# A change to a kernel

A Trainium2 kernel in raw Bass. Each change is traced through the code before it is run; then its result is given, and at the end why.

## The inputs

The reference program's inputs, by name, type and shape:

~~~text
L0_attn_x: float32 [1, 2048, 128]
L0_attn_wq: float32 [128, 128]
L0_attn_w_down: float32 [128, 64]
L0_attn_wk_up: float32 [64, 128]
L0_attn_wv_up: float32 [64, 128]
L0_attn_wo: float32 [128, 128]
L0_ffn_in_proj_w: float32 [384, 128]
L0_ffn_in_proj_b: float32 [384]
L0_ffn_out_proj_w: float32 [128, 128]
L0_ffn_out_proj_b: float32 [128]
L0_ffn_ln1_g: float32 [128]
L0_ffn_ln1_b: float32 [128]
L0_ffn_ln2_g: float32 [128]
L0_ffn_ln2_b: float32 [128]
L0_ffn_wg: float32 [128, 8]
L0_ffn_w1: float32 [8, 128, 512]
L0_ffn_b1: float32 [8, 512]
L0_ffn_w2: float32 [8, 512, 128]
L0_ffn_b2: float32 [8, 128]
~~~

## The kernel

This version passes the check below. Parts that the changes do not touch are left out, as marked.

~~~python
from contextlib import ExitStack
import numpy as np
import concourse.bass as bass
from concourse import mybir
from concourse.alu_op_type import AluOpType as ALU
ACT = mybir.ActivationFunctionType
AX = mybir.AxisListType.X
F32 = mybir.dt.float32
BF16 = mybir.dt.bfloat16
I32 = mybir.dt.int32
P = 128
D = 128
S = 2048
T = S // P
G = 4
GT = T // G
GW = GT * P
E = 8
FF = 512
FC = FF // P
CAP = S // E
H = 16
HD = D // H
NG = 4
GH = H // NG
PAGE = 32
PAGES = S // PAGE
EPS = 1e-5
SCALE = float(HD) ** -0.5
SAFE = 40.0
MASKED = -1e30
Q_PIECE = (2, 0, 0, 0, 1, 1)
K_PIECE = (0, 1, 0, 2, 0, 1)
HALF = P // 2
PAIRS = H // 2
SHIFT_ROW = len(Q_PIECE) * HD
MASK_ROW = SHIFT_ROW + 3
PER_TILE = P // PAGE
USED = MASK_ROW + GT * (PER_TILE - 1)
VW = HD + 1
VC = 32
assert USED <= HALF
def score_units(c):
    whole = [(0, 1), (2, 3)]
    units = []
    for j in range(GT * c):
        units.append([[[(h, j, GW * c, GW, 0)] for h in pair] for pair in whole])
    j, q = GT * c, GW * c
    units.append([[[(h, j, q, 4 * P, 0)] for h in pair] for pair in whole])
    units.append([[[(h, j + 1, q + P, 3 * P, 0), (h, j + 3, q + 3 * P, P, 3 * P)] for h in pair] for pair in whole])
    units.append([[[(h, j + 2, q + 2 * P, 2 * P, 0), (h + 2, j + 2, q + 2 * P, 2 * P, 2 * P)] for h in (0, 1)]])
    return units
BLOCKS = [(c, g) for c in range(G) for g in range(NG)]
GROUPS = [(k, group) for k, (c, _) in enumerate(BLOCKS) for group in score_units(c)]
UNITS = [(k, m, banks) for m, (k, group) in enumerate(GROUPS) for banks in group]
FIRST_UNIT = [min(n for n, unit in enumerate(UNITS) if unit[1] == m) for m in range(len(GROUPS))]
LAST_UNIT = [max(n for n, unit in enumerate(UNITS) if unit[1] == m) for m in range(len(GROUPS))]
LAST_GROUP = [max(m for m, group in enumerate(GROUPS) if group[0] == k) for k in range(len(BLOCKS))]
SLOTS = 3
PB = 8
OB = 2
LAG = 2
TE = GT * E
ORDER = (
# ... lines 65 to 85 left out
def steps(n, engine):
    return [(word[0], int(word[1:])) for word in ORDER[n][engine].split()]
def build(nc, a, out):
    with ExitStack() as ctx:
        def sb(name, shape, dt=F32):
            return ctx.enter_context(nc.sbuf_tensor(name, shape, dt))
        def sem(name):
            return ctx.enter_context(nc.semaphore(name))
        ps = ctx.enter_context(nc.psum_tensor("ps", [P, 8, 512], F32))
# ... lines 95 to 132 left out
        def rows(k):
            return arena[:, S * k:S * (k + 1)].rearrange("p (t d) -> p t d", d=D)
# ... lines 135 to 143 left out
        pexp = arena[:, 6144:14336].rearrange("p (b n) -> p b n", b=PB)
        rope = arena[:, 6144:10240].rearrange("p (b k n) -> p b k n", b=2, k=4)
        square = arena[:, 10240:12288].bitcast(BF16).rearrange("p (w n) -> p w n", w=2 * G)
        shift = arena[0:H, 9216:11264]
# ... lines 148 to 162 left out
        v_st = sb("v_st", [P, T, H, VW])
# ... lines 164 to 176 left out
        piece_dram = nc.dram_tensor("piece_dram", [2, len(Q_PIECE), HD, 2, PAIRS, S], BF16).ap()
        shift_dram = nc.dram_tensor("shift_dram", [H, S], F32).ap()
        row_dram = nc.dram_tensor("row_dram", [H, S], BF16).ap()
        shift3_dram = nc.dram_tensor("shift3_dram", [3, H, S], BF16).ap()
# ... lines 181 to 196 left out
        z_part, x_new = sem("z_part"), sem("x_new")
        proj_mm, rope_part, rotated, high_piece, rest_ready, mid_piece, low_piece = (sem(n) for n in
            ("proj_mm", "rope_part", "rotated", "high_piece", "rest_ready", "mid_piece", "low_piece"))
        v_mm, v_ready, v_ones, piece_out, o_clear = (sem(n) for n in ("v_mm", "v_ready", "v_ones", "piece_out", "o_clear"))
        max_in, max_mm, max_read, top_mm, top_ready, top_out = (sem(n) for n in
            ("max_in", "max_mm", "max_read", "top_mm", "top_ready", "top_out"))
        squared, norm_mm, bound, beyond_mm, flag_ready, true_shift = (sem(n) for n in
            ("squared", "norm_mm", "bound", "beyond_mm", "flag_ready", "true_shift"))
        row_out, shift_in, shift3_out, shift_out = (sem(n) for n in ("row_out", "shift_in", "shift3_out", "shift_out"))
        score_mm, exp_done, pv_done = sem("score_mm"), sem("exp_done"), sem("pv_done")
# ... lines 207 to 211 left out
        CHAIN, BIAS, MISC = 4, 6, 7
        def cols(g):
            return slice(GW * g, GW * (g + 1))
        def bank_tiles(b):
            return ps[:, b, :].rearrange("p (t d) -> p t d", d=D)
        def rows_of(v, n=GT):
            return v.unsqueeze(1).to_broadcast([P, n, D])
        def group(g):
            return slice(GT * g, GT * (g + 1))
        def by_head(w):
            return w.rearrange("p (pair two d) -> p d two pair", two=2, d=HD)
        def by_half(w):
            return w.rearrange("p (d two pair) -> p d two pair", two=2, d=HD)
        def normed_groups(kind):
            return {ROWS: 0, LN2: G - 1}.get(kind, G)
        SMALL, MHA, ROUTE, FOLD = 3, 6, 4, 2
        PACK_DMAS, SHIFT_DMAS = 4, 2
        STORE_DMAS = len(set(Q_PIECE))
        BOUNDS, BOUND_NORMS, BOUND_SHIFT = 7, 2, 5
        @block.sync
        def _(sp):
            def load_x(g):
                sp.dma_start(x_tm[:, group(g), :],
                             a["x"][cols(g), :].rearrange("(t p) d -> p t d", p=P)).then_inc(x_in[g], 16)
# ... lines 236 to 255 left out
            for i, dst in enumerate((cos, sin)):
                sp.dma_start(dst, a["rope"][i]).then_inc(rope_in, 16)
            sp.wait_ge(prep_mm, PREP_MM)
            sp.wait_ge(prep_dve, PREP_DVE)
# ... lines 260 to 263 left out
            def load_packed(from_pairs, pairs, where, done):
                for side in range(2):
                    for half in range(2):
                        src = piece_dram[side, :, :, half, from_pairs, where].rearrange("b d p n -> (b d) p n")
                        sp.dma_start(packed[HALF * half:HALF * half + SHIFT_ROW, side, pairs, where], src).then_inc(done, 16)
            def load_shift_row(g):
                sp.wait_ge(row_out, 16 * (g + 1))
                if g == 0:
                    sp.wait_ge(template_in, 16 * 2 * 2)
                for half in range(2):
                    at = HALF * half + SHIFT_ROW
                    sp.dma_start(packed[at:at + 1, 0, :, cols(g)],
                                 row_dram[PAIRS * half:PAIRS * (half + 1), cols(g)].unsqueeze(0)).then_inc(packed_in[g], 16)
# ... lines 277 to 293 left out
            beyond_safe = sp.value_load(flag[0:1, 0:1], min_val=0, max_val=H)
            with sp.If(beyond_safe > 0):
                for g in range(G):
                    sp.wait_ge(packed_in[g], 16 * (PACK_DMAS + SHIFT_DMAS))
                for half in range(2):
                    at = HALF * half + SHIFT_ROW
                    none = a["template"][0, 0:1].bitcast(BF16).unsqueeze(1).to_broadcast([1, GH // 2, S])
                    sp.dma_start(packed[at:at + 1, 0, 0:GH // 2, :], none).then_inc(max_in, 16)
                sp.sem_inc(top_out, 16)
                with sp.Fori(0, NG) as g:
                    sp.wait_ge(top_mm, g + 1)
                    load_packed(bass.ds(g * (GH // 2), GH // 2), slice(0, GH // 2), slice(0, S), max_in)
                    sp.wait_ge(top_ready, g + 2)
                    dst = shift_dram[bass.ds(g * GH, GH), :].rearrange("h (t p) -> (h t) p", p=P)
                    sp.dma_start(dst, topT[:, :]).then_inc(top_out, 16)
                sp.wait_ge(top_out, 16 + 16 * NG)
                for half in range(2):
                    sp.dma_start(shift[PAIRS * half:PAIRS * (half + 1), :],
                                 shift_dram.rearrange("(p two) n -> two p n", two=2)[half]).then_inc(shift_in, 16)
                sp.wait_ge(top_mm, 1 + NG)
                load_packed(slice(0, GH // 2), slice(0, GH // 2), slice(0, S), max_in)
                sp.wait_ge(max_in, 16 * (SHIFT_DMAS + PACK_DMAS * (NG + 1)))
                sp.wait_ge(true_shift, 4)
                sp.dma_start(shift3_dram.rearrange("k h n -> h k n"), shift3).then_inc(shift3_out, 16)
                sp.wait_ge(shift3_out, 16)
                for half in range(2):
                    at = HALF * half + SHIFT_ROW
                    sp.dma_start(packed[at:at + 3, 0, :, :],
                                 shift3_dram[:, PAIRS * half:PAIRS * (half + 1), :]).then_inc(shift_out, 16)
                sp.wait_ge(shift_out, 16 * 2)
            for g in range(G):
                sp.wait_ge(x_new, 2 * G + g + 1)
                sp.dma_start(out[cols(g), :].rearrange("(t p) d -> p t d", p=P),
                             x_tm[:, GT * g:GT * (g + 1), :]).then_inc(stored, 16)
            sp.wait_ge(stored, 16 * G)
        @block.gpsimd
        def _(pool):
            def ln_rsqrt(kind, n, g):
                t, q, with_offset = group(g), G * n + g, g < normed_groups(kind)
                pool.wait_ge(ln_stats[kind], q + 1)
                pool.tensor_scalar(var_eps[:, t], mv[:, t, 1], EPS, None, ALU.add).then_inc(ln_var[kind], 1)
                if with_offset:
                    pool.tensor_scalar(neg_mean[:, t], mv[:, t, 0], -1.0, None, ALU.mult).then_inc(ln_offset[kind], 1)
                pool.wait_ge(ln_var[kind], q + 1)
                pool.tensor_tensor(rstd[:, t], var_eps[:, t], neg_half[:], ALU.pow).then_inc(ln_rstd[kind], 1)
                if with_offset:
                    pool.wait_ge(ln_rstd[kind], q + 1)
                    pool.wait_ge(ln_offset[kind], 2 * (normed_groups(kind) * n + g) + 1)
                    pool.tensor_tensor(offset[:, t], neg_mean[:, t], rstd[:, t], ALU.mult).then_inc(ln_offset[kind], 1)
            pool.memset(neg_half[:], -0.5).then_inc(prep_pool, 1)
            pool.wait_ge(prep_pool, 1)
            def feed_forward(n):
                for step, g in steps(n, "pool"):
                    if step == "X":
                        ln_rsqrt(ROWS, n, g)
                    elif step == "P":
                        ln_rsqrt(LN1, n, g)
                    elif step == "Z":
                        ln_rsqrt(LN2, n, g)
                    elif step == "F" and n == 0:
                        ln_rsqrt(ATTN, n, g)
                    elif step == "D":
                        pool.wait_ge(const_in, 16 * SMALL)
                        pool.tensor_scalar(lnb[:], lnb[:], 0.5, None, ALU.mult).then_inc(prep_pool, 1)
                        pool.wait_ge(prep_pool, 2)
                    elif step == "B":
                        pool.wait_ge(x_new if n else x_in[g], G + g + 1 if n else 16)
                        pool.tensor_tensor(xb[:, group(g), :], x_tm[:, group(g), :], rows_of(lnb[:, 1, :]),
                                           ALU.add).then_inc(xb_ready, 1)
                    elif step == "E":
                        t, k = g, T * n + g
                        pool.wait_ge(pair_ready, k + 1)
                        if t >= 2:
                            pool.wait_ge(z_ready, k - 1)
                        q = quad[:, t % 2, :]
                        pool.tensor_tensor(q, pair[:, t % 2, 0:2 * D], pair[:, t % 2, 2 * D:4 * D],
                                           ALU.add).then_inc(quad_ready, 1)
                        pool.wait_ge(quad_ready, 2 * k + 1)
                        pool.tensor_tensor(q[:, 0:D], q[:, 0:D], q[:, D:2 * D], ALU.add).then_inc(quad_ready, 1)
                        pool.wait_ge(quad_ready, 2 * k + 2)
                        if t % GT == 0:
                            pool.wait_ge(bias_read, G * n + t // GT + 1)
                        pool.tensor_tensor(y[:, t, :], q[:, 0:D], base[:, t, :], ALU.add).then_inc(z_ready, 1)
            feed_forward(0)
            pool.memset(v_st[:, :, :, HD:VW], 1.0).then_inc(v_ones, 1)
            for w in range(2 * G):
                pool.wait_ge(rope_part, 2 * w + 2)
                if w >= 2:
                    pool.wait_ge(rest_ready, w - 1)
                    pool.wait_ge(squared, w - 1)
                pool.tensor_tensor(rope[:, w % 2, 2, :], rope[:, w % 2, 0, :], rope[:, w % 2, 1, :],
                                   ALU.add).then_inc(rotated, 1)
            feed_forward(1)
        @block.scalar
        def _(act):
            def normalise(kind, n, g, src, dst):
                act.wait_ge(ln_offset[kind], 2 * (normed_groups(kind) * n + g) + 2)
                for t in range(GT * g, GT * (g + 1)):
                    ins = nc.scalar.activation(dst[:, t, :], src[:, t, :], ACT.Identity,
                                               bias=offset[:, t:t + 1], scale=rstd[:, t:t + 1])
                ins.then_inc(normed[kind], 1)
            def copy_turned(kind, n, g, bank, dst):
                act.wait_ge(turned[kind], G * n + g + 1)
                nc.scalar.activation(dst[:, cols(g)], ps[:, bank, :], ACT.Copy).then_inc(copied[kind], 1)
            def feed_forward(n):
                for step, g in steps(n, "act"):
                    q, bank = G * n + g, CHAIN + g % 2
                    if step == "U":
                        copy_turned(OUT, 0, g, g % 2, oT)
                    elif step == "A":
                        copy_turned(ROWS, n, g, bank, xT)
                    elif step == "M":
                        normalise(LN1, n, g, y, y)
                    elif step == "C":
                        act.wait_ge(route_in, 16 * ROUTE)
                        act.wait_ge(turned[Y1], q + 1)
                        nc.scalar.activation(y1T[:, cols(g)], ps[:, bank, :], ACT.Identity,
                                             bias=g1c[:, 1:2], scale=g1c[:, 0:1]).then_inc(copied[Y1], 1)
                    elif step == "L":
                        act.wait_ge(logit_sub, q + 1)
                        nc.scalar.activation(expo[:, group(g), :], logit[:, group(g), :], ACT.Exp).then_inc(exp_ready, 1)
                    elif step == "D":
                        act.wait_ge(prep_mm, 4 + g)
                        nc.scalar.activation(w12[:, 512 * g:512 * (g + 1)], ps[:, g, :], ACT.Copy).then_inc(prep_act, 1)
                    elif step == "K":
                        act.wait_ge(coef_mm, q + 1)
                        nc.scalar.activation(coefT[:, g, :], ps[0:TE, MISC, P * (2 + g % 2):P * (3 + g % 2)],
                                             ACT.Copy).then_inc(coefT_ready, 1)
                    elif step == "B":
                        act.wait_ge(bias_mm, q + 1)
                        nc.scalar.activation(base[:, group(g), :], bank_tiles(BIAS), ACT.Copy).then_inc(bias_read, 1)
                    elif step == "E":
                        t, k = g, T * n + g
                        act.wait_ge(high_mm, k + 1)
                        act.wait_ge(coef_ready, G * n + t // GT + 1)
                        if t >= 2:
                            act.wait_ge(pair_ready, k - 1)
                        for e in range(E // 2, E):
                            cut = slice(D * (e - E // 2), D * (e - E // 2 + 1))
                            ins = nc.scalar.activation(prod[:, t % 2, cut], ps[:, t % 2, cut], ACT.Copy,
                                                       scale=coef[:, t, e:e + 1])
                        ins.then_inc(high_ready, 1)
                    elif step == "V":
                        normalise(LN2, n, g, y, y)
                    elif step == "S":
                        normalise(ATTN, n, g, x_tm, xn)
                    elif step == "T":
                        copy_turned(ATTN, n, g, bank, xT)
            feed_forward(0)
            def take_values(g):
                act.wait_ge(v_mm, g + 1)
                nc.scalar.activation(v_st[:, group(g), :, 0:HD],
                                     ps[:, 4 * (g % 2) + 1, :].rearrange("p (t h d) -> p t h d", h=H, d=HD),
                                     ACT.Copy).then_inc(v_ready, 1)
            for w in range(2 * G + 1):
                if w < 2 * G:
                    act.wait_ge(rotated, w + 1)
                    nc.scalar.activation(piece[:, w % 2, 0, cols(w // 2)], rope[:, w % 2, 2, :],
                                         ACT.Copy).then_inc(high_piece, 1)
                    nc.scalar.activation(square[:, w, :], rope[:, w % 2, 2, :], ACT.Square).then_inc(squared, 1)
                if w >= 1:
                    act.wait_ge(rest_ready, w)
                    nc.scalar.activation(piece[:, (w - 1) % 2, 1, cols((w - 1) // 2)], rope[:, (w - 1) % 2, 3, :],
                                         ACT.Copy).then_inc(mid_piece, 1)
                if w >= 2 and w % 2 == 0:
                    take_values(w // 2 - 1)
            for n in range(len(UNITS)):
                act.wait_ge(score_mm, n + 1)
                if n >= PB:
                    act.wait_ge(pv_done, UNITS[n - PB][1] + 1)
                at = 2 * (n % SLOTS)
                nc.scalar.activation(pexp[:, n % PB, :], ps[:, at:at + 2, :].rearrange("p b n -> p (b n)"), ACT.Exp,
                                     scale=SCALE).then_inc(exp_done, 1)
            feed_forward(1)
        @block.vector
        def _(dve):
            def ln_stats_of(kind, n, g, src):
                for t in range(GT * g, GT * (g + 1)):
                    ins = dve.bn_stats(stats[:, t, :], src[:, t, :])
                ins.then_inc(ln_part[kind], 1)
                dve.wait_ge(ln_part[kind], G * n + g + 1)
                for t in range(GT * g, GT * (g + 1)):
                    ins = dve.bn_aggr(mv[:, t, :], stats[:, t, :])
                ins.then_inc(ln_stats[kind], 1)
            def by_expert(bank_cols, g):
                return ps[:, MISC, bank_cols + TE * g:bank_cols + TE * (g + 1)].rearrange("p (t e) -> p t e", e=E)
            def over_experts(v, g):
                return v[:, group(g)].unsqueeze(2).to_broadcast([P, GT, E])
            def feed_forward(n):
                for step, g in steps(n, "dve"):
                    q, tt = G * n + g, group(g)
                    if step == "O":
                        dve.wait_ge(out_mm, g + 1)
                        dve.tensor_tensor(x_tm[:, tt, :], x_tm[:, tt, :], bank_tiles(2 + g % 2), ALU.add).then_inc(x_new, 1)
                    elif step == "X":
                        dve.wait_ge(x_new if n else x_in[g], G + g + 1 if n else 16)
                        ln_stats_of(ROWS, n, g, x_tm)
                    elif step == "W":
                        dve.wait_ge(mha_in, 16 * MHA)
                        dve.tensor_copy(bv_rep, bv.to_broadcast([P, D])).then_inc(prep_dve, 1)
                        dve.wait_ge(prep_mm, 2)
                        dve.tensor_tensor(w_mha[:], ps[:, BIAS, 0:D], ident[:], ALU.add).then_inc(prep_dve, 1)
                        dve.tensor_tensor(b_mha[:], ps[:, BIAS, D:2 * D], ob_rep, ALU.add).then_inc(prep_dve, 1)
                        dve.wait_ge(prep_mm, 3)
                        dve.tensor_copy(w_mha[:], ps[:, BIAS, 2 * D:3 * D]).then_inc(prep_dve, 1)
                    elif step == "P":
# ... lines 500 to 503 left out
                        for t in range(GT * g, GT * (g + 1)):
                            ins = dve.scalar_tensor_tensor(y[:, t, :], ps[:, CHAIN + g % 2, D * (t % GT):D * (t % GT + 1)],
                                                           rstd[:, t:t + 1], b_mha[:], ALU.mult, ALU.add)
                        ins.then_inc(mha_read, 1)
                        dve.wait_ge(mha_read, q + 1)
# ... lines 509 to 515 left out
                    elif step == "R":
                        if n == 0:
                            dve.wait_ge(route_in, 16 * ROUTE)
                        dve.wait_ge(exp_ready, q + 1)
                        dve.tensor_reduce(row_sum[:, tt], expo[:, tt, :], AX, ALU.add).then_inc(route, 1)
                        dve.scalar_tensor_tensor(ranked[:, tt, :], expo[:, tt, :], 1.0, rank[:, tt, :],
                                                 ALU.is_ge, ALU.mult).then_inc(route, 1)
# ... lines 523 to 534 left out
                                                 ALU.is_le, ALU.mult).then_inc(kept, 1)
                        dve.wait_ge(kept, q + 1)
                        dve.tensor_tensor(coef[:, tt, :], pick[:, tt, :], over_experts(gate, g), ALU.mult).then_inc(coef_ready, 1)
                        dve.wait_ge(coef_ready, q + 1)
                    elif step == "D":
                        dve.wait_ge(fold_in, 16 * FOLD)
                        dve.wait_ge(prep_mm, 6)
                        dve.tensor_tensor(b12_cols, ps[:, 2, 0:E].unsqueeze(1).to_broadcast([P, GT, E]),
                                          b2_t.unsqueeze(1).to_broadcast([P, GT, E]), ALU.add).then_inc(prep_dve, 1)
                    elif step == "H":
                        dve.wait_ge(prep_mm, 7)
                        dve.wait_ge(const_in, 16 * SMALL)
                        dve.tensor_tensor(b12_big[:], ps[0:TE, 2, P:2 * P].unsqueeze(1).to_broadcast([TE, GT, D]),
                                          tile_is[:].unsqueeze(2).to_broadcast([TE, GT, D]), ALU.mult).then_inc(prep_dve, 1)
                        dve.wait_ge(prep_mm, 8)
                        dve.tensor_copy(by_half(wkv[:, 0, :]), by_head(ps[:, 3, 0:D]))
                        dve.tensor_copy(wkv[:, 1, :], ps[:, 3, D:2 * D]).then_inc(prep_dve, 1)
                    elif step == "E":
                        t, k = g, T * n + g
                        dve.wait_ge(low_mm, k + 1)
                        dve.wait_ge(high_ready, k + 1)
                        if t >= 2:
                            dve.wait_ge(quad_ready, 2 * (k - 2) + 1)
                        for e in range(E // 2):
                            ins = dve.scalar_tensor_tensor(pair[:, t % 2, D * e:D * (e + 1)],
                                                           ps[:, 2 + t % 2, D * e:D * (e + 1)], coef[:, t, e:e + 1],
                                                           prod[:, t % 2, D * e:D * (e + 1)], ALU.mult, ALU.add)
                        ins.then_inc(pair_ready, 1)
                    elif step == "Z":
                        dve.wait_ge(z_ready, T * n + GT * (g + 1))
                        ln_stats_of(LN2, n, g, y)
                    elif step == "F":
                        if g < G - 1:
                            dve.wait_ge(normed[LN2], (G - 1) * n + g + 1)
                            dve.tensor_tensor(y[:, tt, :], y[:, tt, :], rows_of(lnb[:, 0, :]), ALU.mult).then_inc(z_part, 1)
                            dve.wait_ge(z_part, q + 1)
                            dve.wait_ge(xb_ready, q + 1)
                            dve.tensor_tensor(x_tm[:, tt, :], y[:, tt, :], xb[:, tt, :], ALU.add).then_inc(x_new, 1)
                        else:
                            dve.wait_ge(ln_stats[LN2], q + 1)
                            for t in range(GT * g, GT * (g + 1)):
                                ins = dve.scalar_tensor_tensor(y[:, t, :], y[:, t, :], mv[:, t, 0:1], lnb[:, 0, :],
                                                               ALU.subtract, ALU.mult)
                            ins.then_inc(z_part, 1)
                            dve.wait_ge(z_part, q + 1)
                            dve.wait_ge(ln_rstd[LN2], q + 1)
                            dve.wait_ge(xb_ready, q + 1)
                            for t in range(GT * g, GT * (g + 1)):
                                ins = dve.scalar_tensor_tensor(x_tm[:, t, :], y[:, t, :], rstd[:, t:t + 1], xb[:, t, :],
                                                               ALU.mult, ALU.add)
                            ins.then_inc(x_new, 1)
                        if n == 0:
                            dve.wait_ge(x_new, g + 1)
                            ln_stats_of(ATTN, n, g, x_tm)
            feed_forward(0)
            dve.wait_ge(att_in, 16 * 5)
            dve.tensor_copy(by_half(wq[:]), by_head(wqo[:, 0, :])).then_inc(prep_dve, 1)
            dve.wait_ge(prep_dve, PREP_DVE + 1)
            for k, w in enumerate((wq[:], wkv[:, 0, :])):
                even_odd = w.rearrange("p (n two head) -> p n two head", two=2, head=H)
                to = wsw[:, k, :].rearrange("p (n two head) -> p n two head", two=2, head=H)
                dve.tensor_scalar(to[:, :, 0, :], even_odd[:, :, 1, :], -1.0, None, ALU.mult).then_inc(prep_dve, 1)
                dve.tensor_copy(to[:, :, 1, :], even_odd[:, :, 0, :]).then_inc(prep_dve, 1)
            dve.wait_ge(rope_in, 16 * 2)
            dve.memset(bound_k[:, 0:1], 0.0)
            dve.memset(worst[:, 0:1], 0.0)
            def bound_rows(g):
                at = BOUNDS * g
                norms = [ps[0:H, 4 * (g % 2) + 2 * side, :] for side in range(2)]
                for side in range(2):
                    dve.wait_ge(norm_mm, 2 * g + side + 1)
                    dve.tensor_reduce(longest[:, side, g:g + 1], norms[side], AX, ALU.max).then_inc(bound, 1)
                dve.wait_ge(bound, at + 2)
                dve.tensor_tensor(bound_k[:, g + 1:g + 2], bound_k[:, g:g + 1], longest[:, 1, g:g + 1], ALU.max).then_inc(bound, 1)
                dve.wait_ge(bound, at + 3)
                dve.tensor_scalar(line[:, g:g + 1], bound_k[:, g + 1:g + 2], -0.51, None, ALU.mult).then_inc(bound, 1)
                dve.wait_ge(bound, at + 4)
                dve.tensor_scalar(shift_row[:, cols(g)], norms[0], -0.51, line[:, g:g + 1], ALU.mult, ALU.add).then_inc(bound, 1)
                dve.tensor_tensor(bound_qk[:, g:g + 1], longest[:, 0, g:g + 1], bound_k[:, g + 1:g + 2], ALU.add).then_inc(bound, 1)
                dve.wait_ge(bound, at + 6)
                dve.tensor_tensor(worst[:, g + 1:g + 2], worst[:, g:g + 1], bound_qk[:, g:g + 1], ALU.max).then_inc(bound, 1)
            for w in range(2 * G + 2):
                if w < 2 * G:
                    g, side = w // 2, w % 2
                    dve.wait_ge(proj_mm, w + 1)
                    if w >= 2:
                        dve.wait_ge(rotated, w - 1)
                    for k, table in enumerate((cos, sin)):
                        dve.tensor_tensor(rope[:, w % 2, k, :], ps[:, 4 * (g % 2) + 2 * side + k, :],
                                          table[:, cols(g)], ALU.mult).then_inc(rope_part, 1)
                if 1 <= w <= 2 * G:
                    v = w - 1
                    dve.wait_ge(high_piece, v + 1)
                    if v >= 2:
                        dve.wait_ge(low_piece, v - 1)
                    dve.tensor_tensor(rope[:, v % 2, 3, :], rope[:, v % 2, 2, :], piece[:, v % 2, 0, cols(v // 2)],
                                      ALU.subtract).then_inc(rest_ready, 1)
                if w >= 2:
                    v = w - 2
                    dve.wait_ge(mid_piece, v + 1)
                    dve.tensor_tensor(piece[:, v % 2, 2, cols(v // 2)], rope[:, v % 2, 3, :],
                                      piece[:, v % 2, 1, cols(v // 2)], ALU.subtract).then_inc(low_piece, 1)
                if w >= 3 and w % 2 == 1:
                    bound_rows((w - 3) // 2)
            dve.wait_ge(bound, BOUNDS * G)
            dve.tensor_scalar(beyond[:, 0:1], worst[:, G:G + 1], 2 * SAFE / SCALE, None, ALU.is_le).then_inc(bound, 1)
            dve.wait_ge(bound, BOUNDS * G + 1)
            dve.tensor_scalar(beyond[:, 1:2], beyond[:, 0:1], -1.0, 1.0, ALU.mult, ALU.add).then_inc(bound, 1)
            dve.wait_ge(beyond_mm, 1)
            dve.tensor_scalar(flag[:], ps[0:1, 0, 0:1], -2.0, None, ALU.mult).then_inc(flag_ready, 1)
            dve.wait_ge(flag_ready, 1)
            beyond_safe = dve.value_load(flag[0:1, 0:1], min_val=0, max_val=H)
            with dve.If(beyond_safe > 0):
                dve.memset(top[:, GH * T:P], 0.0).then_inc(max_read, 2)
                dve.sem_inc(top_ready, 1)
                with dve.Fori(0, NG) as gg:
                    for m in range(GH * T):
                        t = m % T
                        dve.wait_ge(max_mm, gg * (GH * T) + m + 1)
                        flat = ps[:, 4 * (m % 2):4 * (m % 2) + 4, :].rearrange("p b n -> p (b n)")
                        dve.tensor_reduce(top[:, m:m + 1], flat[:, 0:P * (t + 1)], AX, ALU.max).then_inc(max_read, 1)
                    dve.wait_ge(top_mm, gg + 2)
                    dve.wait_ge(top_out, gg * 16 + 16)
                    dve.tensor_scalar(topT[:], ps[0:GH * T, 0, 0:P], -1.0, None, ALU.mult).then_inc(top_ready, 1)
                dve.wait_ge(shift_in, 16 * 2)
                dve.tensor_copy(shift3[:, 0, :], shift).then_inc(true_shift, 1)
                dve.wait_ge(true_shift, 1)
                dve.tensor_tensor(shift_rest, shift, shift3[:, 0, :], ALU.subtract).then_inc(true_shift, 1)
                dve.wait_ge(true_shift, 2)
                dve.tensor_copy(shift3[:, 1, :], shift_rest).then_inc(true_shift, 1)
                dve.wait_ge(true_shift, 3)
                dve.tensor_tensor(shift3[:, 2, :], shift_rest, shift3[:, 1, :], ALU.subtract).then_inc(true_shift, 1)
                dve.wait_ge(true_shift, 4)
            dve.memset(ps[:, 6:8, :], 0.0).then_inc(o_clear, 1)
            for k, (c, g) in enumerate(BLOCKS):
                b = k % OB
                dve.wait_ge(pv_done, LAST_GROUP[k] + 1)
                dve.tensor_copy(o_sb[:, b, :], ps[:, 6 + b, :]).then_inc(o_copied, 1)
                dve.wait_ge(o_turned, k + 1)
                turned_o = ps[:, 6 + b, :].rearrange("p (t h v) -> p t h v", h=GH, v=VC)
                dve.reciprocal(den[:, b, :, :], turned_o[:, :, :, HD]).then_inc(den_ready, 1)
                dve.wait_ge(den_ready, k + 1)
                dst = attn_tm[:, group(c), GH * HD * g:GH * HD * (g + 1)]
                dve.tensor_tensor(dst.rearrange("p t (h d) -> p t h d", d=HD), turned_o[:, :, :, 0:HD],
                                  den[:, b, :, :].unsqueeze(3).to_broadcast([P, GT, GH, HD]),
                                  ALU.mult).then_inc(o_read, 1)
            feed_forward(1)
        @block.tensor
        def _(pe):
            def turn(kind, g, src):
                for k in range(GT):
                    ins = pe.transpose(ps[:, CHAIN + g % 2, P * k:P * (k + 1)], src[:, GT * g + k, :], ident[:])
                ins.then_inc(turned[kind], 1)
            def by_tile(bank, g, lhs, rhs, done):
                for k in range(GT):
                    n = P * (GT * g + k)
                    ins = pe.matmul(ps[:, bank, D * k:D * (k + 1)], lhs[:, n:n + P], rhs, start=True, stop=True)
                ins.then_inc(done, 1)
            misc_read = {"L": logit_sub, "R": kept, "K": coefT_ready}
            misc_steps = [(step, G * n + g) for n in range(2) for step, g in steps(n, "pe") if step in misc_read]
            def misc_free(step, q):
                at = misc_steps.index((step, q))
                if at:
                    last, of = misc_steps[at - 1]
                    pe.wait_ge(misc_read[last], of + 1)
            def feed_forward(n):
                for step, g in steps(n, "pe"):
                    q, bank = G * n + g, CHAIN + g % 2
                    if step in misc_read:
                        misc_free(step, q)
                    if step == "W":
                        pe.wait_ge(mha_in, 16 * MHA)
                        pe.matmul(ps[:, BIAS, 0:D], wv, woT, start=True, stop=True).then_inc(prep_mm, 1)
                        pe.wait_ge(prep_dve, 1)
                        pe.matmul(ps[:, BIAS, D:2 * D], bv_rep, woT, start=True, stop=True).then_inc(prep_mm, 1)
                        pe.wait_ge(prep_dve, 3)
# ... lines 711 to 816 left out
            def project(g):
                pe.wait_ge(copied[ATTN], g + 1 if g == 0 else G)
                if g >= 2:
                    pe.wait_ge(bound, BOUNDS * (g - 2) + BOUND_SHIFT)
                    pe.wait_ge(v_ready, g - 1)
                    pe.wait_ge(rope_part, 4 * (g - 2) + 4)
                for side in range(2):
                    for k, lhs in enumerate(((wq[:], wsw[:, 0, :]), (wkv[:, 0, :], wsw[:, 1, :]))[side]):
                        ins = pe.matmul(ps[:, 4 * (g % 2) + 2 * side + k, :], lhs, xT[:, cols(g)], start=True, stop=True)
                    ins.then_inc(proj_mm, 1)
            def norms_and_values(g):
                for side in range(2):
                    pe.wait_ge(squared, 2 * g + side + 1)
                    pe.wait_ge(rope_part, 4 * g + 2 * side + 2)
                    pe.matmul(ps[0:H, 4 * (g % 2) + 2 * side, :], head_of[:], square[:, 2 * g + side, :],
                              start=True, stop=True).then_inc(norm_mm, 1)
                by_tile(4 * (g % 2) + 1, g, xT, wkv[:, 1, :], v_mm)
            for g in range(G + 1):
                if g < G:
                    project(g)
                if g >= 1:
                    norms_and_values(g - 1)
            pe.wait_ge(v_ready, G)
            pe.wait_ge(bound, BOUNDS * G + 2)
            pe.matmul(ps[0:1, 0, 0:1], beyond[:, 1:2], neg_half[0:H, 0:1], start=True, stop=True).then_inc(beyond_mm, 1)
            pe.wait_ge(flag_ready, 1)
            beyond_safe = pe.value_load(flag[0:1, 0:1], min_val=0, max_val=H)
            with pe.If(beyond_safe > 0):
                pe.sem_inc(top_mm, 1)
                with pe.Fori(0, NG) as gg:
                    pe.wait_ge(max_in, gg * (16 * PACK_DMAS) + 16 * (SHIFT_DMAS + PACK_DMAS))
                    pe.wait_ge(top_ready, gg + 1)
                    for m in range(GH * T):
                        h, t = m // T, m % T
                        pe.wait_ge(max_read, gg * (GH * T) + m + 1)
                        rows = slice(HALF * (h % 2), HALF * (h % 2) + SHIFT_ROW)
                        masked = slice(HALF * (h % 2), HALF * (h % 2) + USED)
                        for n in range(0, P * t, 512):
                            w = min(512, P * t - n)
                            pe.matmul(ps[:, 4 * (m % 2) + n // 512, 0:w], packed[rows, 0, h // 2, P * t:P * (t + 1)],
                                      packed[rows, 1, h // 2, n:n + w], start=True, stop=True,
                                      tile_position=(HALF * (h % 2), 0))
                        ins = pe.matmul(ps[:, 4 * (m % 2) + t // GT, P * (t % GT):P * (t % GT + 1)],
                                        packed[masked, 0, h // 2, P * t:P * (t + 1)],
                                        packed[masked, 1, h // 2, P * t:P * (t + 1)], start=True, stop=True,
                                        tile_position=(HALF * (h % 2), 0))
                        ins.then_inc(max_mm, 1)
                    pe.wait_ge(max_read, gg * (GH * T) + GH * T + 2)
                    pe.transpose(ps[:, 0, 0:P], top[:], ident[:]).then_inc(top_mm, 1)
                pe.wait_ge(top_ready, 1 + NG)
                pe.wait_ge(shift_out, 16 * 2)
            def scores(n):
                k, _, banks = UNITS[n]
                c, g = BLOCKS[k]
                if n == 0 or UNITS[n - 1][0] != k and g == 0:
                    pe.wait_ge(packed_in[c], 16 * (PACK_DMAS + SHIFT_DMAS))
                if n >= SLOTS:
                    pe.wait_ge(exp_done, n - SLOTS + 1)
                for i in range(len(banks[0])):
                    for b in range(2):
                        h, j, q, w, col = banks[b][i]
                        rows = slice(HALF * b, HALF * b + (USED if j >= GT * c else MASK_ROW))
                        pair = (GH * g + h) // 2
                        ins = pe.matmul(ps[:, 2 * (n % SLOTS) + b, col:col + w], packed[rows, 1, pair, P * j:P * (j + 1)],
                                        packed[rows, 0, pair, q:q + w], start=True, stop=True,
                                        tile_position=(HALF * b, 0))
                ins.then_inc(score_mm, 1)
            def values(m):
                k, group_units = GROUPS[m]
                c, g = BLOCKS[k]
                first = m == 0 or GROUPS[m - 1][0] != k
                pe.wait_ge(exp_done, LAST_UNIT[m] + 1)
                if first and k >= OB:
                    pe.wait_ge(o_read, k - OB + 1)
                pieces = [(FIRST_UNIT[m] + u, b, block) for u, banks in enumerate(group_units)
                          for b in range(2) for block in banks[b]]
                for n, b, (h, j, q, w, col) in sorted(pieces, key=lambda x: (x[2][1], x[2][0])):
                    ins = pe.matmul(ps[32 * h:32 * h + VW, 6 + k % OB, q - GW * c:q - GW * c + w],
                                    v_st[:, j, GH * g + h, :], pexp[:, n % PB, 512 * b + col:512 * b + col + w],
                                    start=(j == 0), stop=(j == GT * c + 2), tile_position=(0, 32 * h), skip_group_check=True)
                ins.then_inc(pv_done, 1)
            def turn_output(k):
                pe.wait_ge(o_copied, k + 1)
                for j in range(GT):
                    ins = pe.transpose(ps[:, 6 + k % OB, P * j:P * (j + 1)], o_sb[:, k % OB, P * j:P * (j + 1)], ident[:])
                ins.then_inc(o_turned, 1)
            pe.wait_ge(o_clear, 1)
            turning = {min(LAST_GROUP[k] + LAG, len(GROUPS) - 1): k for k in range(len(BLOCKS))}
            done = 0
            for m in range(len(GROUPS)):
                while done < min(LAST_UNIT[m] + SLOTS, len(UNITS)):
                    scores(done)
                    done += 1
                values(m)
                if m in turning:
                    turn_output(turning[m])
            pe.wait_ge(o_read, len(BLOCKS))
            feed_forward(1)
PREP_MM, PREP_DVE = 8, 7
def bf16_bits(x):
    return (x.astype(np.float32).view(np.uint32) >> 16).astype(np.uint16)
def constants():
    inv = 1.0 / 10000.0 ** (np.arange(0, HD, 2, dtype=np.float32) / HD)
    ang = np.outer(np.arange(S, dtype=np.float32), inv)
    rope = np.stack([np.cos(ang), np.sin(ang)]).astype(np.float32)
    rope = np.repeat(rope.transpose(0, 2, 1), 2 * H, axis=1)
    te = np.arange(P)
    tile, page = np.arange(S) // P % GT, np.arange(S) % P // PAGE
    q_side = np.zeros((USED - SHIFT_ROW, S))
    k_side = np.zeros((USED - SHIFT_ROW, S))
    k_side[0:3] = 1
    for i in range(GT):
        for r in range(1, PER_TILE):
            at = MASK_ROW - SHIFT_ROW + i * (PER_TILE - 1) + r - 1
            q_side[at] = (tile == i) & (page < r)
            k_side[at] = np.where((tile == i) & (page == r), MASKED, 0.0)
    return {
        "ident": np.eye(P, dtype=np.float32),
        "centre": (np.eye(P) - 1.0 / D).astype(np.float32),
        "tri": bf16_bits(np.stack([np.triu(np.ones((P, P))), np.ones((P, P))], axis=1)),
        "tile_is": (te[:TE, None] // E == np.arange(GT)[None, :]).astype(np.float32),
        "rank": np.tile(E - np.arange(E, dtype=np.float32), T),
        "head_of": bf16_bits(te[:, None] % H == np.arange(H)[None, :]),
        "rope": rope,
        "template": bf16_bits(np.stack([q_side, k_side])),
    }
def kernel(**inputs):
    import concourse.bacc as _bacc
    from concourse.bass_utils import run_bass_kernel_spmd as _run
    v = {k: np.asarray(x) for k, x in inputs.items()}
    arrays = {
        "x": v["L0_attn_x"].reshape(S, D),
        "wv": v["L0_ffn_in_proj_w"][2 * D:3 * D], "bv": v["L0_ffn_in_proj_b"][2 * D:3 * D].reshape(D, 1),
        "woT": v["L0_ffn_out_proj_w"].T, "ob": v["L0_ffn_out_proj_b"],
        "g1c": np.stack([v["L0_ffn_ln1_g"], v["L0_ffn_ln1_b"]], axis=1),
        "lnb": np.stack([v["L0_ffn_ln2_g"], v["L0_ffn_ln2_b"]]),
        "wg": v["L0_ffn_wg"], "w1T": v["L0_ffn_w1"].transpose(0, 2, 1), "w2": v["L0_ffn_w2"],
        "b1_t": v["L0_ffn_b1"].reshape(E, P, FC).transpose(1, 2, 0), "b2_t": v["L0_ffn_b2"].T,
        "wq": v["L0_attn_wq"], "wo": v["L0_attn_wo"], "w_downT": v["L0_attn_w_down"].T,
        "wk_up": v["L0_attn_wk_up"], "wv_up": v["L0_attn_wv_up"],
    }
    arrays.update(constants())
    arrays = {k: np.ascontiguousarray(x) for k, x in arrays.items()}
    nc = _bacc.Bacc("TRN2", target_bir_lowering=False, num_devices=1)
    a = {k: nc.dram_tensor(f"in_{k}", x.shape, mybir.dt.from_np(x.dtype), kind="ExternalInput").ap()
         for k, x in arrays.items()}
    out = nc.dram_tensor("out_rows", (S, D), F32, kind="ExternalOutput").ap()
    build(nc, a, out)
    r = _run(nc, [{f"in_{k}": x for k, x in arrays.items()}], core_ids=[0])
    return r.results[0]["out_rows"].reshape(1, S, D)
~~~

## The check

Each version is built for the chip and then run in the instruction-level simulator with its race detector on. The run must end, and the outputs must be finite and agree with the reference within bounds. A version can fail by a data race, a semaphore race, a deadlock, NaN or inf, wrong values, a read of memory that it has not written, or a refusal by the build. The simulator fills memory that was never written with NaN and refuses most reads of bytes that still belong to an earlier tile.

## Change 1, to the kernel above

~~~diff
--- before.py
+++ after.py
@@ -376,13 +376,6 @@
                         pool.tensor_tensor(y[:, t, :], q[:, 0:D], base[:, t, :], ALU.add).then_inc(z_ready, 1)
             feed_forward(0)
             pool.memset(v_st[:, :, :, HD:VW], 1.0).then_inc(v_ones, 1)
-            for w in range(2 * G):
-                pool.wait_ge(rope_part, 2 * w + 2)
-                if w >= 2:
-                    pool.wait_ge(rest_ready, w - 1)
-                    pool.wait_ge(squared, w - 1)
-                pool.tensor_tensor(rope[:, w % 2, 2, :], rope[:, w % 2, 0, :], rope[:, w % 2, 1, :],
-                                   ALU.add).then_inc(rotated, 1)
             feed_forward(1)
         @block.scalar
         def _(act):
@@ -617,11 +610,15 @@
                 if w < 2 * G:
                     g, side = w // 2, w % 2
                     dve.wait_ge(proj_mm, w + 1)
-                    if w >= 2:
-                        dve.wait_ge(rotated, w - 1)
                     for k, table in enumerate((cos, sin)):
                         dve.tensor_tensor(rope[:, w % 2, k, :], ps[:, 4 * (g % 2) + 2 * side + k, :],
                                           table[:, cols(g)], ALU.mult).then_inc(rope_part, 1)
+                    dve.wait_ge(rope_part, 2 * w + 2)
+                    if w >= 2:
+                        dve.wait_ge(rest_ready, w - 1)
+                        dve.wait_ge(squared, w - 1)
+                    dve.tensor_tensor(rope[:, w % 2, 2, :], rope[:, w % 2, 0, :], rope[:, w % 2, 1, :],
+                                      ALU.add).then_inc(rotated, 1)
                 if 1 <= w <= 2 * G:
                     v = w - 1
                     dve.wait_ge(high_piece, v + 1)
~~~

### Trace

**Step 1. The diff.**
- Hunk 1 removes GpSimd's loop over `w`: the add into `rope[:, w % 2, 2, :]`, its `rotated` increment, and the waits on `rope_part`, `rest_ready` and `squared`.
- Hunk 2 drops `dve.wait_ge(rotated, w - 1)` in front of the two products into `rope[:, w % 2, 0:2, :]`. It puts the add on VectorE behind those products, with the three waits from hunk 1. No PSUM bank, shape or allocation changes.

**Step 2. Operands of the moved add.** `rope` is `arena[:, 6144:10240]`, 4096 elements as b=2, k=4, n=512. All three operands are SBUF on partitions 0 to 127, so both inputs start in the same quadrant and the add is not the first instruction of the VectorE hang pattern. The instruction is legal on VectorE.

**Step 3. Read after write on slots 0 and 1.** Each trip increments `rope_part` twice. `dve.wait_ge(rope_part, 2 * w + 2)` asks for 2 at w=0, 10 at w=4 and 16 at w=7, exactly the count after that trip's two products. VectorE is the only incrementer, and it issues no later product before the wait passes. The add reads written bytes.

**Step 4. Write after read on slot 2.** The add of trip w overwrites `rope[:, w % 2, 2, :]`, last filled at w-2. Its readers are ScalarE's Copy (`high_piece`), ScalarE's Square (`squared`) and VectorE's subtract (`rest_ready`).
- `squared >= w - 1` is the Square of trip w-2.
- `rest_ready >= w - 1` is the subtract with v = w-2, issued by VectorE in trip w-1. At w=2 it needs 1, made in trip 1; at w=7 it needs 6, made in trip 6.
- That subtract stood behind `wait_ge(high_piece, v + 1)`, which covers the Copy and also the earlier add, since the Copy waited on `rotated >= v + 1`.

Slot 2 is ordered.

**Step 5. Write after read on slots 0 and 1: is it still ordered without `wait_ge(rotated, w - 1)`?** The products of trip w overwrite the bytes that add(w-2) reads. Both are now on VectorE. The Trainium skill, "VectorE: DVE Perf Modes", warns that consecutive instructions on this engine are not fenced by the drain, so a semaphore chain is sought rather than queue order.
- w=2: trip 1 ran `dve.wait_ge(high_piece, 1)` with v=0. `high_piece` reaches 1 on completion of ScalarE's Copy at w=0, behind `act.wait_ge(rotated, 1)`, which add(0) raises on completion. VectorE passes that wait before issuing the products of trip 2.
- w=5: trip 4 waited `high_piece >= 4`; ScalarE's Copy at w=3 waited `rotated >= 4`, which is add(3).
- w=7: trip 6 waited `high_piece >= 6`, implying `rotated >= 6`, which is add(5).

In general trip w-1 waits `high_piece >= w - 1`, which implies `rotated >= w - 1`. The removed wait is implied through ScalarE.

**Step 6. Can the new waits close a cycle with ScalarE?** ScalarE's trip w: wait `rotated >= w + 1`, Copy, Square, wait `rest_ready >= w`, mid piece, and at even w >= 2 `take_values(w // 2 - 1)` with `v_mm >= w // 2`.
- VectorE's trip w makes add(w) first. It needs `squared >= w - 1` from ScalarE's trip w-2, whose opening needs add(w-2) and the end of ScalarE's trip w-3.
- It then waits `high_piece >= w` (ScalarE trip w-1), raises `rest_ready` to w, and waits `mid_piece >= w - 1`, made in ScalarE's trip w-1 after `rest_ready >= w - 1` from VectorE's trip w-1.

Every need points to an earlier trip, provided `take_values` does not block, which depends on TensorE.

**Step 7. Through TensorE.** Its order is project(0), project(1), norms(0), project(2), norms(1), project(3), norms(2), norms(3).
- norms(0) needs `squared >= 2`, `rope_part >= 4`: VectorE trips 0 and 1 (`proj_mm` 1, 2) and ScalarE trips 0 and 1. It gives `norm_mm` 2 and `v_mm` 1.
- VectorE trip 2: `proj_mm >= 3` from project(1); `rest_ready >= 1`, `squared >= 1` hold; add(2). ScalarE trip 2 waits `rest_ready >= 2` (VectorE trip 2), then `v_mm >= 1`, available.
- VectorE trip 3: add(3) needs `squared >= 2`; `high_piece >= 3` and `mid_piece >= 2` come from ScalarE trip 2; `bound_rows(0)` needs `norm_mm >= 2`. `bound` passes 5.
- project(2) needs `bound >= 5`, `v_ready >= 1`, `rope_part >= 4`: all met, so `proj_mm` reaches 6. VectorE trip 4 needs 5, `squared >= 3`, then `high_piece >= 4` (ScalarE trip 3, after add(3) and `take_values(0)`).
- norms(1) needs `squared >= 4` (ScalarE trip 3), `rope_part >= 8`; it feeds `take_values(1)` in ScalarE trip 4 and `bound_rows(1)` in VectorE trip 5.
- project(3) needs `bound >= 12` from trip 5, `v_ready >= 2`, `rope_part >= 8`. VectorE trip 6 needs `proj_mm >= 7`, and trip 5 needs nothing from project(3).
- norms(2) needs `squared >= 6`; `bound_rows(2)` in trip 7 follows. norms(3) needs `squared >= 8` from ScalarE trip 7, after add(7), which comes early in VectorE trip 7. `bound_rows(3)` is in trip 9.

The schedule runs to the end of the loop with `rotated` at 8.

**Step 8. First writes to aliased bytes.** `rope` shares `arena` with other views. Add(0) and add(1) write slot 2 after `rope_part >= 2` and `>= 4`, the same waits as before. GpSimd's program order also placed them after its `feed_forward(0)`. Did that carry an order that is now lost? GpSimd's last writes there signal `z_ready`, `xb_ready`, `ln_rstd` and `ln_offset`; VectorE's printed steps "Z" and "F" wait on the first two and on `ln_rstd[LN2]`. The ATTN statistics feed ScalarE's "S" and "T" steps and so `copied[ATTN]`, which `project` waits on before `proj_mm` rises. Some of the other arena views and `ORDER` are in lines left out.

**Step 9. GpSimd's `feed_forward(1)` without the loop in front.** It formerly began only after `rope_part >= 16`. Its printed steps each carry a wait: "X" on `ln_stats[ROWS] >= G + g + 1`, "B" on `x_new >= G + g + 1`, "P" and "Z" on `ln_stats`, "E" on `pair_ready >= T + t + 1`. All are raised by VectorE's own `feed_forward(1)`, after attention. "D" writes `lnb` behind `const_in` only; its wait `prep_pool >= 2` counts one memset plus one halving, which fits a single run, and the pass it belongs to is set by the unprinted `ORDER`. The printed steps lose no order.

**Step 10. The `v_ones` memset.** It used to precede the adds in GpSimd's queue. Could the reader of `v_st[..., HD:VW]` have leaned on `rotated`? The memset carries its own `then_inc(v_ones, 1)`, and no GpSimd wait stood between it and add(0). The wait on `v_ones` is not among the printed lines, so nothing printed shows a lost edge; this is the one place that stays open.

**Step 11. Semaphores and values.** `rotated` has one incrementer, in order, and ScalarE is now its only printed waiter. The thresholds on `rest_ready` and `squared` are unchanged and count single-engine increments. Both engines compute this add in fp32.

**Step 12. Weighing.** No printed access loses its order, no cycle forms, and operands are legal. The riskiest new access is the product into `rope[:, w % 2, k, :]` over what add(w-2) read; `dve.wait_ge(high_piece, v + 1)` in trip w-1 closes it through `act.wait_ge(rotated, w + 1)`. A residual race could only sit in unprinted lines. The forecast is a pass.

Verdict before the run: it passes the check (chance of passing: 90 in 100).

### Result

The version failed with a data race.

~~~text
RaceCondition: Single-core race (core 0)
READ(v_st) without proper synchronization with prior op WRITE(v_st) which is Pool instruction #114, but this READ is only synchronized with Pool instructions through #113.
Prior Instruction I-497 :  PL Memset out=[dt.float32@v_st_set+8:[[2304, 128], [9, 256]]] mode=Const constant=1065353216  update:S[v_ones]++1
Current Instruction I-4194 :  PE Matmult wait:S[exp_done]>=2 out=[dt.float32@ps_set+3072:[[4096, 9], [1, 512]]] in=[dt.float32@arena_set+6144:[[14336, 128], [1, 512]], dt.float32@v_st_set:[[2304, 128], [1, 9]]] start_tensor_calc=True stop_tensor_calc=False tile_size=(128, 32) tile_position=(0, 0) 
~~~

## Trying a fix

Step 10 asked about this edge but left it open. Pool instruction #114 (I-497) is the memset of `v_st[:, :, :, HD:VW]`; the reader is the PE matmul I-4194, the first one of `values(0)`, whose nine `v_st` columns include that ninth one. Its wait `exp_done >= 2` and `pe.wait_ge(v_ready, G)` cover ScalarE's work, not the memset; PE is ordered only behind Pool #113. Before, Pool's adds followed the memset, and their `rotated` reached PE through ScalarE's `squared`. Hunk 1, by removing that loop, cut the path: `rotated` now comes from VectorE. The repair must put the memset's completion before PE's first read. One `v_ones` wait beside `o_clear`, ahead of all `values` calls, does so and leaves the add on VectorE. No other printed access shows the same slip.

~~~diff
--- before.py
+++ after.py
@@ -899,4 +899,5 @@
                 ins.then_inc(o_turned, 1)
             pe.wait_ge(o_clear, 1)
+            pe.wait_ge(v_ones, 1)
             turning = {min(LAST_GROUP[k] + LAG, len(GROUPS) - 1): k for k in range(len(BLOCKS))}
             done = 0
~~~

The memset raises `v_ones` once on completion, and PE now waits for 1 before every `values` call, so all reads of the ones column are ordered. No cycle appears: the memset follows only GpSimd's `feed_forward(0)`, which needs nothing from attention. GpSimd's `feed_forward(1)` is tied to VectorE's work after attention by its own printed waits. The remaining risk is a second lost order in left-out lines, hidden by this stop; a pass is likely. Chance of passing: 93 in 100.

The patched version passed the check.

The run confirms that ordering the memset before PE's reads ends the race; the patched version was not run on a chip. The patch cures the fault and keeps the add on VectorE. It also holds the first `scores` behind the memset, though `values` alone reads `v_st`. "tied to VectorE's work after attention by its own printed waits" leaves out step "D", which waits on `const_in`; which pass runs it is set by `ORDER`, in lines left out.

## Why change 1 failed

The message shows the rule for this pair: a read on another engine of what a compute instruction wrote must be synchronized with that instruction, or with a later compute instruction or drain in its engine's stream, and an earlier position does not count. Before the change, Pool's later adds carried the memset's position to TensorE; no printed wait names `v_ones`.

The Trainium skill, "Trainium Architecture — The Big Picture", states that engines synchronize only through semaphores, so the edge is missing on a chip too: a late memset would leave stale bytes in the column that feeds `den`. The long stretch of work between the two likely hides it (not run).

The trace in hindsight. Step 10 asked the right question, "Could the reader of `v_st[..., HD:VW]` have leaned on `rotated`?", and left it open with "nothing printed shows a lost edge". It assumed that a semaphore with an increment also has a waiter, for which the printed code gave no ground. The printed lines did show that the only printed path was cut: `values` itself waits on `exp_done` and `o_read`, no printed wait of TensorE names `v_ones`, and every printed path from the memset to `values` began at Pool's `rotated` increment. That no left-out line holds another path was shown by the run.

"no GpSimd wait stood between it and add(0)" is false: `pool.wait_ge(rope_part, 2 * w + 2)` stood there, though it orders nothing about the memset. Step 12's "No printed access loses its order" and "A residual race could only sit in unprinted lines" are false; writer and reader are both printed. Step 1 listed the waits removed but not what the `rotated` increment vouched for. The counts in steps 3 to 7 hold, and the patched version passes with them unchanged.

To carry over. When an instruction that increments a semaphore moves off an engine, list the earlier reads and writes in that engine's stream and find, for each conflicting access on another engine that comes after them, a wait that still covers them. A `then_inc` on a semaphore that nothing waits on orders nothing.
